# A change to a kernel

A Trainium2 kernel in raw Bass. Each change is traced through the code before it is run; then its result is given, and at the end why.

## The inputs

From the reference program:

~~~python
kernel_name = 'mk_xattn_ffn_d2_seqx_r8_d02bc0'
~~~

The reference program's inputs, by name, type and shape:

~~~text
x: float32 [64, 64, 256]
ctx_2048: float32 [64, 64, 256]
L0_xattn_Wq: float32 [64, 64]
L0_xattn_bq: float32 [64]
L0_xattn_Wk: float32 [64, 64]
L0_xattn_bk: float32 [64]
L0_xattn_Wv: float32 [64, 64]
L0_xattn_bv: float32 [64]
L0_xattn_Wo: float32 [64, 64]
L0_xattn_bo: float32 [64]
L0_ffn_W_router: float32 [256, 64]
L0_ffn_W_gate: float32 [64, 256, 96]
L0_ffn_W_up: float32 [64, 256, 96]
L0_ffn_W_down: float32 [64, 96, 256]
L1_xattn_Wq: float32 [64, 64]
L1_xattn_bq: float32 [64]
L1_xattn_Wk: float32 [64, 64]
L1_xattn_bk: float32 [64]
L1_xattn_Wv: float32 [64, 64]
L1_xattn_bv: float32 [64]
L1_ffn_router_weight: float32 [256, 64]
L1_ffn_gate_proj: float32 [64, 256, 96]
L1_ffn_up_proj: float32 [64, 256, 96]
L1_ffn_down_proj: float32 [64, 96, 256]
~~~

## The kernel

This version passes the check below. Parts that the changes do not touch are left out, as marked.

~~~python
from contextlib import ExitStack
import numpy as np
import concourse.bass as bass
from concourse import mybir
F32 = mybir.dt.float32
BF16 = mybir.dt.bfloat16
I32 = mybir.dt.int32
U32 = mybir.dt.uint32
ALU = mybir.AluOpType
ACT = mybir.ActivationFunctionType
AX = mybir.AxisListType
P = 128
B, C, T = 64, 64, 256
NH, HC = 8, 8
PAIRS = B // 2
TOKENS = B * C
E, I, K = 64, 96, 8
CAP = 2 * (512 * K) // E
TILES0 = TOKENS * K // P + E
UNITS = 16
HALF = 16
HALVES = 2
# ... lines 23 to 27 left out
MAXROW = 6 * HC
SCALE = float(HC) ** -0.5
# ... lines 30 to 42 left out
LAG = dict(load=0, comb=1, front=2, stack=3, smax=4, attn=5, back=6, route=7, place=8, post=9)
STEPS = PAIRS + LAG["post"]
FB = 8
PACK = 4
BITS = 6
# ... lines 48 to 52 left out
FULL = 6
PRODUCTS = (0, 1, 2, 3)
ADDED, TWO, ONE, ALL, MOMENTS = (4, 5, 7, 8), 6, 7, 9, (10, 11)
def units_of_products(s0):
    if s0 >= FULL:
        return PRODUCTS
    return (12, 13, 14, 15) if s0 == FULL - 2 else (8, 9, 10, 11)
def units_of_sum(s0):
    if s0 >= FULL:
        return ADDED, TWO, ONE, ALL, MOMENTS
    if s0 == FULL - 1:
# ... lines 64 to 74 stand in the diff
    def on(self, stage):
        return 0 <= self.s0 - LAG[stage] < PAIRS
    def buf(self, stage):
        return (self.s0 - LAG[stage]) % NB
    def pair(self, stage):
        return self.s0 - LAG[stage] + self.it * 3
    def n(self, stage, per=1, extra=None):
        t0 = self.s0 - LAG[stage] + PAIRS * self.L
        extra = per if extra is None else extra
        return self.it * (3 * per) + (per * t0 + extra)
    def nbuf(self, stage, per=16):
        b = self.buf(stage)
        uses = len([t for t in range(PAIRS) if t % NB == b])
        t0 = self.s0 - LAG[stage]
        return self.it * per + per * (uses * self.L + t0 // NB + 1)
    def n1(self, stage, per=1, extra=None):
        extra = per if extra is None else extra
        return self.it * (3 * per) + (per * (self.s0 - LAG[stage]) + extra)
    def nbuf1(self, stage, per=16):
        return self.it * per + per * ((self.s0 - LAG[stage]) // NB + 1)
# ... lines 95 to 112 stand in the diff
def row(t, n=P):
    return bass.ds(t * n, n)
def build(nc, x, ctx, tables, wts, out):
    stack = ExitStack()
    with stack:
        def sb(name, shape, dt=F32):
            return stack.enter_context(nc.sbuf_tensor(name, shape, dt))
        def sem(name):
            return stack.enter_context(nc.semaphore(name))
        def sems(name, n=NB):
# ... lines 123 to 132 left out
        psS = [stack.enter_context(nc.psum_tensor(f"psS{i}", [P, 512], F32)) for i in range(3)]
        psE = [stack.enter_context(nc.psum_tensor(f"psE{i}", [P, 512], F32)) for i in range(2)]
        psO = stack.enter_context(nc.psum_tensor("psO", [P, 512], F32))
        psM = [stack.enter_context(nc.psum_tensor(f"psM{i}", [P, 512], F32)) for i in range(2)]
        ident = sb("ident", [P, P])
# ... lines 138 to 153 left out
        row_all = sb("row_all", [P, PAIRS * K], I32)
        guard = sb("guard", [1, 1], I32)
        guard_f = sb("guard_f", [P, 4, E])
        top_all = sb("top_all", [P, PAIRS * K])
        w_all = sb("w_all", [P, PAIRS * K])
# ... lines 159 to 176 left out
        def ab(name, shape, dt=F32):
            return att.enter_context(nc.sbuf_tensor(name, shape, dt))
# ... lines 179 to 196 left out
        osb = ab("osb", [P, HALVES, T])
        rec = ab("rec", [P, 2, UNITS])
        nrm = ab("nrm", [P, 2, P])
# ... lines 200 to 233 left out
        def fb(name, shape, dt=F32):
            return ffn.enter_context(nc.sbuf_tensor(name, shape, dt))
# ... lines 236 to 247 left out
        rowd = fb("rowd", [P, PAIRS * K])
        expert_i = fb("expert_i", [P, PAIRS * K], I32)
        expert = fb("expert", [P, PAIRS * K])
# ... lines 251 to 268 left out
        s_qp, s_kp, s_qr, s_kr, s_qk = (sem(n) for n in ("s_qp", "s_kp", "s_qr", "s_kr", "s_qk"))
        s_p1, s_rem, s_p2, s_p3 = (sem(n) for n in ("s_p1", "s_rem", "s_p2", "s_p3"))
        s_score, s_max = sem("s_score"), sem("s_max")
        s_mhi, s_mT, s_mlo = sems("s_mhi", 2), sems("s_mT", 2), sems("s_mlo", 2)
        s_st, s_exp = sem("s_st"), sem("s_exp")
        s_pv, s_oev = sem("s_pv"), sem("s_oev")
        s_vp, s_v = sem("s_vp"), sem("s_v")
        s_ot, s_nrm = sems("s_ot", 2), sems("s_nrm", 2)
# ... lines 277 to 284 left out
        s_chain = sem("s_chain")
# ... lines 286 to 296 left out
            eng.drain().then_inc(s_bar, 1)
            eng.wait_ge(s_bar, 5 * k)
        def wait(eng, semaphore, value):
            if not isinstance(value, int) or value > 0:
                eng.wait_ge(semaphore, value)
        def hold(eng, semaphore, value):
            wait(eng, semaphore, value)
        def uses_of(b):
            return len([t for t in range(PAIRS) if t % NB == b])
        def last(st, stage, per=1, back=1):
# ... lines 307 to 313 stand in the diff
            if before:
                name, stage = before
                if name == "LIST":
                    pe.wait_ge(s_list, then.n1(stage))
                elif name == "NT" and st.L == 1:
                    pe.wait_ge(s_x1, then.n(stage))
                else:
                    pe.wait_ge(FREE[name], then.n(stage))
            return psM[at]
        def over_k(tile):
# ... lines 324 to 336 stand in the diff
            def __init__(self, layer, s0, it=0):
                self.L, self.s0, self.it = layer, s0, it
            def on(self, stage):
                return 0 <= self.s0 - FLAG[stage] < JOBS[self.L]
            def job(self, stage):
                return self.s0 - FLAG[stage] + self.it * FB
            def pair_job(self, stage):
                return (self.s0 - FLAG[stage]) // 2 + self.it * (FB // 2)
            def buf(self, stage, n=FB):
                return (self.s0 - FLAG[stage]) % n
            def n(self, stage, back=0):
                return self.it * FB + (self.s0 - FLAG[stage] + 1 - back + (JOBS[0] if self.L else 0))
            def nbuf0(self, stage, back=0):
                return self.it * 16 + 16 * ((self.s0 - FLAG[stage]) // FB + 1 - back)
        def slots(layer, body, look_up=None, before=None, aside=None, table=None):
            end = JOBS[layer] + FLAG["D"]
            table = {} if table is None else table
            for s in range(end):
# ... lines 355 to 358 left out
                body(Slot(layer, s), table)
                if aside and s // FB < PAIRS:
                    aside(s // FB, s % FB)
        def first_rows(table, s):
            lo, hi = len(table), min(s + 2 * FB - FLAG["gather"], TILES0)
            if lo < hi:
                _, values = nc.values_load_multi_w_load_instructions(
# ... lines 366 to 368 left out
        def experts(table, s):
            lo, hi = len(table), min(s + 2 * FB, TILES0)
            if lo < hi:
                _, words = nc.values_load_multi_w_load_instructions(
# ... lines 373 to 377 left out
        def load_weights(eng, layer, e):
            at = E - 1 - e
            eng.dma_start(wt[:, at, 0:4 * I], wts["gu"][layer][:, e, :]).then_inc(d_w[e // FB], 16)
            eng.dma_start(wt[0:I, at, 4 * I:WIDTH], wts["dn"][layer][:, e, :]).then_inc(d_w[e // FB], 16)
        def load_soon(sp, first, n):
            sp.wait_ge(s_max, UNITS * PAIRS)
            sp.wait_ge(s_exp, UNITS * PAIRS)
            sp.wait_ge(s_pv, 4 * PAIRS)
            for e in range(first, first + n):
                load_weights(sp, 0, e)
        def clear_end(eng, engine):
            eng.wait_ge(s_guard, 1)
            eng.wait_ge(d_zero, 16 * CLEARS)
            _, ends = nc.values_load_multi_w_load_instructions(
# ... lines 392 to 394 left out
        def sp_slot(st, first_row):
            sp = nc.sync
            if st.on("gather"):
# ... lines 398 to 400 left out
                if job >= ZERO_ODD and (job - ZERO_ODD) % ODD_EVERY == 0 and (job - ZERO_ODD) // ODD_EVERY <= PAIRS:
# ... lines 402 to 410 left out
        def by_channel(eng, dst, src):
            for c in range(HC):
                part = src.rearrange("(j c r) t -> c j r t", j=2, r=8)[c]
                eng.dma_start(dst[2 * HC * c:2 * HC * (c + 1), :], part).then_inc(d_table, 16)
        @block.sync
        def _(sp):
# ... lines 417 to 421 left out
            def load_x(st):
                b, t = st.buf("load"), st.pair("load")
                hold(sp, s_xn, last(st, "load", back=NB))
                sp.dma_start(xin[b][:, :], (x, x1_d)[st.L][row(t), :]).then_inc(d_x[b], 16)
            def load_ctx(st):
                b, t = st.buf("comb"), st.pair("comb")
                hold(sp, s_vp, last(st, "comb", back=NB))
                sp.dma_start(ctx_t[b][:, :], ctx[row(t), :]).then_inc(d_ctx[b], 16)
            load_x(Step(0, LAG["load"]))
            load_ctx(Step(0, LAG["comb"]))
# ... lines 432 to 444 left out
            def body(st):
                L = st.L
                first = L == 0 and st.s0 == 0
# ... lines 448 to 471 left out
                if st.on("attn"):
                    b = st.buf("attn")
                    for i, (part, made) in enumerate(((mhi[1], s_mhi[1]), (mlo[1], s_mlo[1]))):
                        sp.wait_ge(made, st.n("attn"))
# ... lines 476 to 503 left out
                if st.on("smax"):
                    b = st.buf("smax")
                    for i, (part, made) in enumerate(((mhi[0], s_mhi[0]), (mlo[0], s_mlo[0]))):
                        sp.wait_ge(made, st.n("smax"))
# ... lines 508 to 535 left out
        def _(pool):
# ... lines 537 to 555 left out
            def body(st):
# ... lines 557 to 585 left out
                def roots():
# ... lines 587 to 590 left out
                    if st.on("route"):
                        pool.wait_ge(s_mvr, st.n("route"))
# ... lines 593 to 637 left out
                else:
                    if 0 < st.s0 < FULL:
                        for k in range(AHEAD_OF_ROOTS, K):
                            gather(Step(1, st.s0 - 1), k, 0)
                    if st.s0 >= FULL:
                        for k in range(K):
                            gather(st, k, PACE[L][k])
                    elif st.s0 == FULL - 1:
# ... lines 646 to 649 left out
                    if st.s0 < FULL - 1:
                        for k in range(AHEAD_OF_ROOTS):
                            gather(st, k, 0)
                    elif st.s0 == FULL - 1:
# ... lines 654 to 671 left out
            for L in range(2):
# ... lines 673 to 677 left out
                if L == 1:
                    pool.wait_ge(d_zero, 16 * (CLEARS + PAIRS + 1))
# ... lines 680 to 688 left out
        def _(act):
# ... lines 690 to 693 left out
            def body(st):
                L = st.L
                def o_out(stage, half):
                    if not st.on(stage):
                        return
                    act.wait_ge(s_pv, st.n(stage, 4, 2 * half + 2))
                    if half == 0:
                        wait(act, s_ot[1], last(st, stage))
                    a.copy(osb[:, half, :], psO[:, half * T:(half + 1) * T]).then_inc(s_oev, 1)
                def max_rows(stage, h):
                    act.wait_ge(s_mT[h], st.n(stage))
                    before = Step(L, st.s0 - 1, st.it)
                    if before.s0 >= LAG[stage]:
                        act.wait_ge(d_max[h][before.buf(stage)], before.nbuf(stage, 32))
                    a.copy(mhi[h][:, :], psM[item_bank(L, f"mT{h}")][0:16, 0:P]).then_inc(s_mhi[h], 1)
                filled = L == 1 and st.s0 == FULL - 2
                for u in range(UNITS):
# ... lines 711 to 713 left out
                    if st.on("attn"):
                        act.wait_ge(s_st, st.n("attn", UNITS, u + 1))
                        if u % 4 == 0:
                            wait(act, s_pv, st.n("attn", 4, u // 4 - 2))
                        gr = (4 * (st.s0 - LAG["attn"]) + u // 4) % 3
# ... lines 719 to 721 left out
                    if L == 1 and u in products and st.on("comb"):
                        k = products.index(u)
# ... lines 724 to 727 left out
                    if L == 1 and u in (15 if filled else 7, 5) and st.on("front"):
                        b, i = st.buf("front"), 1 if u == 5 else 0
                        act.wait_ge((s_qp, s_kp)[i], st.n("front"))
                        wait(act, s_rem, last(st, "front", back=NB))
                        ps = psE[0] if filled and i == 0 else psM[item_bank(1, "QK"[i])]
                        a.activation(qk[b][:, i, :], ps[:, 0:T], ACT.Identity,
                                     bias=bias_c[:, 5 + i:6 + i]).then_inc((s_qr, s_kr)[i], 1)
                    if L == 1 and u == 10 and st.on("post"):
                        act.wait_ge(s_eq, st.n1("post"))
# ... lines 737 to 743 stand in the diff
                                     bias=bias[:, 7:8]).then_inc(s_nt, 1)
                    if u == 12:
                        o_out("attn", 0)
                    if u == 1 and st.on("attn"):
                        max_rows("attn", 1)
                    if u == (10, 11)[L] and st.on("route"):
# ... lines 750 to 760 stand in the diff
                                     scale=rstd[:, 0, 0:1]).then_inc(s_xn, 1)
                    if u == (6, 8)[L] and st.on("route"):
                        b = st.buf("route")
                        if L == 0:
                            wait(act, d_sent[b], lastbuf(st, "route", 16 * K))
                        else:
                            wait(act, d_xn[b], st.nbuf1("route") - 16)
                        a.activation(xr[b][:, 0:T], x1[b][:, :], ACT.Identity, bias=rstd[:, 1, 1:2],
                                     scale=rstd[:, 0, 1:2]).then_inc(s_xr, 1)
                    if u == 4 and st.on("smax"):
                        b = st.buf("smax")
                        act.wait_ge(s_vp, st.n("smax"))
                        if L == 1 and st.s0 == LAG["smax"]:
                            act.wait_ge(s_clear, 2)
                        wait(act, s_pv, last(st, "smax", 4, back=NB))
                        to = v[b][:, 0, 0, 0:1]
                        a.copy(bass.AP(to.tensor, to.offset, [list(to.ap[0]), [64, UNITS], [32 + HALF, 2], [1, HC]]),
                               psM[item_bank(L, "V")][:, 0:2 * P].rearrange("p (h o c) -> p h o c", o=2, c=HC))\
                         .then_inc(s_v, 1)
                    if u == (15 if filled else (11, 9)[L]) and st.on("front"):
                        b = st.buf("front")
                        act.wait_ge(s_qk if L == 0 else s_qr, st.n("front"))
                        wait(act, d_parts[b], lastbuf(st, "front", 16 * 6))
                        a.copy(parts[b][:, :, 0, :], qk[b][:, :, :]).then_inc(s_p1, 1)
                    if u == 13 and st.on("route"):
                        act.wait_ge(s_lgp, st.n("route"))
                        wait(act, s_mask, last(st, "route"))
                        wait(act, s_ex, last(st, "route"))
                        a.copy(logit[:, :], psM[item_bank(L, "LG")][:, 0:E]).then_inc(s_logit, 1)
                    if u == (15 if filled else 13) and st.on("front"):
# ... lines 791 to 793 left out
                    if u == 2 and st.on("place"):
                        b = st.buf("place")
                        if L == 1:
                            act.wait_ge(s_top, st.n("place"))
                            wait(act, s_ex, st.n("place", 1, 0))
                            a.mul(ntop[:, :], top[b][:, 0:1], -1.0).then_inc(s_ntop, 1)
                        act.wait_ge(s_ntop, st.n("place"))
                        wait(act, s_wk if L == 0 else s_wall, st.n1("place", 1, 0))
# ... lines 802 to 805 left out
            def slot_body(st, table):
# ... lines 807 to 818 left out
                if st.on("D") and st.L == 0:
                    act.wait_ge(s_yp, st.n("D"))
                    wait(act, d_y[st.buf("D")], st.nbuf0("D", 1))
                    a.copy(y[st.buf("D")], psM[st.buf("D", 2)][:, 0:T]).then_inc(s_y, 1)
            for L in range(2):
                steps(L, body)
                act.wait_ge((s_wk, s_wall)[L], PAIRS)
# ... lines 826 to 830 left out
        def _(dve):
            v_ = nc.vector
            class Chain:
                n, it, per = 0, 0, 0
                marks = {}
                def add(self, ins, name=None):
                    ins.then_inc(s_chain, 1)
                    self.n += 1
                    self.marks[name] = self.n
                def join(self, name=None):
                    n = self.marks[name] if name else self.n
                    if isinstance(self.it, int):
                        dve.wait_ge(s_chain, n)
                    else:
                        hold(dve, s_chain, self.it * self.per + n)
            ch = Chain()
# ... lines 847 to 863 left out
            v_.memset(pad[0:2 * 2 * HC, 0, :], 1.0).then_inc(s_pad, 1)
# ... lines 865 to 879 left out
            v_.scalar_tensor_tensor(tri0[:, :], ident[:, :], CHOSEN, tri[:, :], ALU.mult, ALU.add)
# ... lines 881 to 887 left out
            for i, (L, n) in enumerate(place_of):
# ... lines 889 to 897 left out
            def body(st):
                L, it = st.L, st.it
                def red(u):
                    b = st.buf("smax")
                    bg, tt = u // 2, u % 2
                    dve.wait_ge(s_score, st.n("smax", UNITS, u + 1))
                    v_.tensor_reduce(mx[b][:, bg // 4, :].rearrange("p (h r) -> p h r", h=2)[:, :, (bg % 4) * 2 + tt],
                                     psS[(UNITS * (st.s0 - LAG["smax"]) + u) % 3][:, :].rearrange("p (h s) -> p h s", h=2), AX.X, ALU.max, negate=True)\
                      .then_inc(s_max, 1)
                def split_max(stage, h):
                    dve.wait_ge(s_mhi[h], st.n(stage))
# ... lines 909 to 923 stand in the diff
                    b = st.buf("front")
                    ps = psM[item_bank(0, "QK"[i])]
                    dve.wait_ge((s_qp, s_kp)[i], st.n("front"))
                    wait(dve, s_qk, last(st, "front"))
                    v_.scalar_tensor_tensor(rope[:, 0, i, :], ps[:, 0:T], bias_c[:, 2 * i:2 * i + 1], cos[:, :],
                                            ALU.add, ALU.mult)
                    v_.scalar_tensor_tensor(rope[:, 1, i, :], ps[:, T:2 * T], bias_c[:, 2 * i + 1:2 * i + 2], sin[:, :],
                                            ALU.add, ALU.mult).then_inc((s_qr, s_kr)[i], 1)
                def add_row(st, k):
                    b = st.buf("comb")
# ... lines 934 to 941 left out
                def sums(st, u):
# ... lines 943 to 950 left out
                    if u == two:
                        dve.wait_ge(s_comb, st.n1("comb", 4))
                        ch.add(v_.tensor_tensor(ys[:, 0:2, :], ys[:, 0:2, :], ys[:, 2:4, :], ALU.add), "two")
                    if u == added[2]:
                        add_row(st, 6)
                    if u == one:
                        ch.join("two")
                        ch.add(v_.tensor_tensor(ys[:, 0, :], ys[:, 0, :], ys[:, 1, :], ALU.add), "one")
                    if u == added[3]:
                        add_row(st, 7)
                    if u == all_:
                        ch.join("one")
# ... lines 963 to 965 left out
                    if u == moments[0]:
                        dve.wait_ge(s_x2, st.n1("comb"))
                        ch.add(v_.bn_stats(stats[:, 0, :], x2[b][:, :]), "stats0")
                    if u == moments[1]:
                        if st.on("front") or st.on("route"):
                            dve.wait_ge(s_rstd, 4 * st.roots())
                        wait(dve, s_xn, last(st, "comb"))
                        ch.join("stats0")
                        v_.bn_aggr(mv[:, 0, :], stats[:, 0, :]).then_inc(s_mvx, 1)
                filled = L == 1 and st.s0 == FULL - 2
                for u in range(UNITS):
                    if st.on("smax"):
# ... lines 978 to 980 left out
                    if u == 3 and st.on("place"):
                        dve.wait_ge(s_rkp, st.n("place"))
                        wait(dve, s_tot, st.n("place", 1, 0))
                        now, left = (tally[(st.s0 - LAG["place"] + i) % 2] for i in range(2))
                        v_.tensor_tensor(now[:, :, :], psM[item_bank(L, "RK")][:, 0:2 * E].rearrange("p (h e) -> p h e", h=2),
                                         left[:, 1:2, :].broadcast_to((P, 2, E)), ALU.add).then_inc(s_tot, 1)
                    if u == 4 and st.on("place"):
                        b = st.buf("place")
                        dve.wait_ge(s_tot, st.n("place"))
                        v_.max(chosen[b][:, :], tally[(st.s0 - LAG["place"]) % 2][:, 0, :]).then_inc(s_chosen, 1)
                    if u == 5 and st.on("place") and L == 1:
                        b = st.buf("place")
                        dve.wait_ge(s_chosen, st.n("place"))
                        wait(dve, s_lhs, st.n1("place", 1, 0))
                        wait(dve, s_eq, st.n1("place", 1, 0))
                        ch.add(v_.tensor_tensor(ranks[:, :, :], chosen[b][:, :].bitcast(I32).unsqueeze(1).broadcast_to((P, 2, K)),
                                                fields[:, :, :], ALU.bitwise_and), "ranks")
                    if L == 1 and u == 8 and st.on("back"):
                        b = st.buf("back")
                        dve.wait_ge(s_ntp, st.n("back"))
                        dve.wait_ge(d_xres[b], st.nbuf("back"))
# ... lines 1002 to 1008 stand in the diff
                        wait(dve, s_hote, st.n1("post", 1, 0))
                        wait(dve, s_lsp, st.n1("post", 1, 0))
                        v_.tensor_tensor(hote[:, 0, :, :], over_k(expert_at), over_e(ranks[:, 1, :]), ALU.is_equal)\
                          .then_inc(s_eq, 1)
                    if u == 5 and st.on("place") and L == 0:
                        b = st.buf("place")
                        dve.wait_ge(s_chosen, st.n1("place"))
                        v_.tensor_scalar(row_all[:, row(st.pair("place"), K)], chosen[b][:, :], -CHOSEN, None, ALU.add)\
                          .then_inc(s_posi, 1)
                    if L == 1 and st.s0 >= FULL - 1:
                        sums(st, u)
                    if filled and u == 7:
                        split_max("smax", 0)
                        sums(Step(1, FULL - 3), 0)
                    if L == 1 and st.s0 < FULL - 1 and st.s0 != FULL - 3 and u == 15:
                        sums(st, 0)
                    if u == 4 and st.on("place"):
                        dve.wait_ge(s_ex, st.n("place"))
                        if L == 0:
                            ch.add(v_.tensor_reduce(den[:, 0:1], ex[:, 0:K], AX.X, ALU.add), "den")
                        else:
                            ch.add(v_.scalar_tensor_tensor(exm[:, :], ex[:, :], 1.0, mask[st.buf("place")][:, :], ALU.mult,
                                                           ALU.mult, accum_out=den[:, 0:1]), "den")
                    if u == 6 and st.on("place"):
                        ch.join("den")
                        ch.add(v_.reciprocal(den[:, 1:2], den[:, 0:1]), "inv")
                    if u == 9 and st.on("place"):
                        b = st.buf("place")
                        ch.join("inv")
                        if L == 0:
                            v_.tensor_scalar(w_all[:, row(st.pair("place"), K)], ex[:, 0:K], den[:, 1:2], None,
                                             ALU.mult).then_inc(s_wk, 1)
                        else:
                            v_.tensor_scalar(xr[b][:, T:T + E], exm[:, :], den[:, 1:2], None, ALU.mult)\
                              .then_inc(s_wall, 1)
                    if L == 0 and u == 4 and st.on("front"):
# ... lines 1045 to 1059 stand in the diff
                        v_.tensor_tensor(hotr[:, :, :], over_k(rank_at), over_e(ranks[:, 0, :], P), ALU.is_equal)\
                          .then_inc(s_lhs, 1)
                    if u == 2 and st.on("attn"):
                        split_max("attn", 1)
                    if L == 0 and u == 12 and st.on("back"):
                        b = st.buf("back")
                        dve.wait_ge(s_wo, st.n("back"))
                        dve.wait_ge(d_xres[b], st.nbuf("back"))
                        wait(dve, d_x1[b], lastbuf(st, "back"))
                        v_.scalar_tensor_tensor(x1[b][:, :], psM[item_bank(0, "WO")][:, 0:T], bias[:, 4:5], xres[b][:, :],
                                                ALU.add, ALU.add).then_inc(s_x1, 1)
                    if L == 1 and u == 15 and st.on("post"):
                        ps = psM[item_bank(1, "LIST")]
                        dve.wait_ge(s_lsp, st.n1("post"))
                        wait(dve, s_list, st.n1("post", 1, 0))
                        ch.add(v_.scalar_tensor_tensor(id_acc[:, :], ps[:, 0:E], float(P * st.pair("post")), id_acc[:, :],
                                                       ALU.mult, ALU.add), "ids")
                        ch.join("ids")
                        v_.tensor_tensor(id_acc[:, :], ps[:, E:2 * E], id_acc[:, :], ALU.add).then_inc(s_list, 1)
                    if u == 13 - 2 * L and st.on("back"):
                        b = st.buf("back")
                        dve.wait_ge(s_x1, st.n("back"))
                        wait(dve, s_xr, last(st, "back"))
                        ch.add(v_.bn_stats(stats[:, 1, :], x1[b][:, :]), "stats1")
                    if u == 14 and st.on("route"):
                        b = st.buf("route")
                        hold(dve, s_logit, st.n("route"))
                        v_.max(top[b][:, :], logit[:, :]).then_inc(s_top, 1)
                    if L == 0 and u == 9 and st.on("comb"):
                        b = st.buf("comb")
                        dve.wait_ge(d_x[b], st.nbuf("comb"))
                        ch.add(v_.bn_stats(stats[:, 0, :], xin[b][:, :]), "stats0")
                    if u == 14 and (st.on("front") or st.on("route")):
                        dve.wait_ge(s_rstd, 4 * st.roots())
                    if u == 14 and st.on("back"):
                        ch.join("stats1")
                        v_.bn_aggr(mv[:, 1, :], stats[:, 1, :]).then_inc(s_mvr, 1)
                    if L == 0 and u == 15 and st.on("comb"):
                        wait(dve, s_xn, last(st, "comb"))
                        ch.join("stats0")
                        v_.bn_aggr(mv[:, 0, :], stats[:, 0, :]).then_inc(s_mvx, 1)
                    if u == 15 and st.on("route"):
                        b = st.buf("route")
                        hold(dve, s_top, st.n("route"))
                        hold(dve, s_ex, last(st, "route"))
                        if L == 0:
                            v_.tensor_scalar(ntop[:, :], top[b][:, 0:1], -1.0, None, ALU.mult).then_inc(s_ntop, 1)
                        ch.add(v_.match_replace(rest[:, :], top[b][:, :], logit[:, :], -3.0e38), "rest")
                        ch.join("rest")
                        v_.tensor_tensor(mask[b][:, :], rest[:, :], logit[:, :], ALU.not_equal).then_inc(s_mask, 1)
                        if L == 0:
                            ch.add(v_.max_index(topi[b][:, :], top[b][:, :], logit[:, :]), "topi")
                    if u == 1 and st.on("place") and L == 0:
                        ch.join("topi")
                        v_.tensor_copy(top_all[:, row(st.pair("place"), K)], topi[st.buf("place")][:, :])
            def link(ins):
                ch.add(ins)
                ch.join()
            def clear_rows():
                full, spare_row, there, gap = (guard_f[:, i, :] for i in range(4))
                dve.wait_ge(s_tot, PAIRS)
# ... lines 1121 to 1129 left out
            def tiles_table():
# ... lines 1131 to 1138 left out
                v_.tensor_copy(cumT[:, :], psM[0][0:E, 0:P]).then_inc(s_r1, 1)
# ... lines 1140 to 1144 left out
                link(v_.tensor_copy(cnt[:, 3, :], psM[1][:, 0:E]))
# ... lines 1146 to 1163 left out
                for f in range(PACK - 1, 0, -1):
                    whole = tab_p[0:1, :] if f < PACK - 1 else tab_e[0:1, :, f]
                    ins = v_.scalar_tensor_tensor((tab_p if f > 1 else tabpack)[0:1, :], whole, float(1 << BITS),
# ... lines 1167 to 1169 left out
                ins.then_inc(s_r3, 1)
            def in_order(t, c):
# ... lines 1172 to 1174 left out
                if c == 1:
                    ins = v_.tensor_tensor(fhot[:, :, :], over_k(iota_e),
                                           expert[:, here].unsqueeze(2).broadcast_to((P, K, E)), ALU.is_equal)
                elif c == 2:
                    ins = v_.tensor_tensor(match[:, :, :], expert[:, here].unsqueeze(2).broadcast_to((P, K, K)),
                                           top_all[:, here].unsqueeze(1).broadcast_to((P, K, K)), ALU.is_equal)
                elif c == 3:
                    ins = v_.tensor_tensor(fhot[:, :, :], fhot[:, :, :], over_k(cnt[:, 5, :]), ALU.mult)
                elif c == 4:
                    ins = v_.tensor_tensor(match[:, :, :], match[:, :, :],
                                           w_all[:, here].unsqueeze(1).broadcast_to((P, K, K)), ALU.mult)
                elif c == 5:
                    ins = v_.tensor_reduce(rowd[:, here], fhot[:, :, :], AX.X, ALU.add)
                elif c == 6:
                    ins = v_.tensor_reduce(w_all[:, here], match[:, :, :], AX.X, ALU.add)
                else:
                    return
                ins.then_inc(s_match, 1)
            def all_rows():
                dve.wait_ge(s_match, 6 * PAIRS)
# ... lines 1195 to 1205 left out
            def slot_body(st, table):
# ... lines 1207 to 1226 left out
                if L == 1 and st.on("D"):
# ... lines 1228 to 1232 left out
                    v_.tensor_scalar(y[b], psM[st.buf("D", 2)][:, 0:T], wcol[b][:, 0:1], None, ALU.mult)\
# ... lines 1234 to 1252 left out
        def _(pe):
            m_ = nc.tensor
            barrier(pe, 1)
            def body(st):
                L = st.L
                def scores(u):
                    b, bg, tt = st.buf("smax"), u // 2, u % 2
                    if u == 0:
                        pe.wait_ge(d_stack[b], st.nbuf("smax", 16 * 4))
                    wait(pe, s_max, st.n("smax", UNITS, u - 2))
                    m_.matmul(psS[(UNITS * (st.s0 - LAG["smax"]) + u) % 3][:, :], q2[b][:, bg, tt * P:(tt + 1) * P], k2[b][:, bg, :],
                              start=True, stop=True).then_inc(s_score, 1)
                def scores_t(u):
                    b, bg, hh = st.buf("attn"), unit_at(u) // 2, unit_at(u) % 2
                    if L == 1 and st.s0 == FULL - 1 and u == 0:
                        pe.wait_ge(s_qr, st.n("front", 1, 0))
                    if u % 8 == 0:
                        pe.wait_ge(d_max[u // 8][b], st.nbuf("attn", 32))
                    wait(pe, s_exp, st.n("attn", UNITS, u - 1))
                    ring = u % 2
                    for i in range(2):
                        ins = m_.matmul(psE[ring][:, i * T:(i + 1) * T],
                                        k2[b][:, bg, hh * T + i * P:hh * T + (i + 1) * P], q2[b][:, bg, :],
                                        start=True, stop=True)
                    ins.then_inc(s_st, 1)
                def values(stage, q):
# ... lines 1279 to 1281 left out
                    gr = (4 * (st.s0 - LAG[stage]) + q) % 3
                    pe.wait_ge(s_exp, st.n(stage, UNITS, 4 * q + 4))
                    pe.wait_ge(s_v, st.n(stage))
                    half, second = q // 2, q % 2
                    if not second:
                        wait(pe, s_oev, st.n(stage, 2, half))
                    for i in range(2):
                        for j in range(4):
                            ins = m_.matmul(psO[32 * j:32 * j + 32, half * T:(half + 1) * T],
                                            v[b][:, i, unit_at(4 * q + j), :], prob[gr][:, j, i * T:(i + 1) * T],
                                            start=(i + second == 0), stop=(i + second == 2))
                    ins.then_inc(s_pv, 1)
                def product(item, stage, ready, terms, done, n=T):
                    for semaphore, value in ready:
                        pe.wait_ge(semaphore, value)
                    ps = psE[0] if item == "Q" and L == 1 and st.s0 == FULL - 2 else bank(pe, st, item)
                    for i, (lhs, rhs) in enumerate(terms):
                        if rhs is None:
                            w = lhs.shape[1] if len(lhs.shape) == 2 else 32
                            ins = m_.transpose(ps[0:w, i * P:(i + 1) * P], lhs, ident[:, :])
                        else:
                            ins = m_.matmul(ps[:, i * n:(i + 1) * n], lhs, rhs, start=True, stop=True)
                    ins.then_inc(done, 1)
                def q_rows(st):
                    b = st.buf("front")
                    product("Q", "front", [(s_xn, st.n("front"))],
                            [(wbd[L][n][:, :], xn[b][:, :]) for n in ("qr", "q")[L]], s_qp)
                for u in range(UNITS):
                    if st.on("smax"):
                        scores(u)
                    if st.on("attn"):
                        scores_t(u)
                    if u == 1 and st.on("attn"):
                        product("mT1", "attn", [(s_max, st.n("attn", UNITS))],
                                [(mx[st.buf("attn")][:, 1, :], None)], s_mT[1])
                    if u == 2 and st.on("place"):
                        b = st.buf("place")
                        product("RK", "place", [(s_mask, st.n("place"))],
# ... lines 1320 to 1326 stand in the diff
                    if u == 4 and st.on("front"):
                        b = st.buf("front")
                        product("K", "front", [(d_ctx[b], st.nbuf("front"))],
                                [(wbd[L][n][:, :], ctx_t[b][:, :]) for n in ("ks", "k")[L]], s_kp)
                    if u == 3 and st.on("smax"):
# ... lines 1332 to 1345 stand in the diff
                        b = st.buf("route")
                        product("XT", "route", [(s_xr, st.n("route"))],
                                [(xr[b][:, i * P:(i + 1) * P], None) for i in range(2)], s_xtp)
                    if u == 12 and st.on("back") and L == 0:
                        product("WO", "back", [(s_nt, st.n("back"))], [(wbd[0]["o"][:, :], nt[:, :])], s_wo)
                    if u == 15 and st.on("front") and L == 1 and st.s0 == FULL - 2:
                        q_rows(st)
                    if u == 13 and st.on("route"):
                        pe.wait_ge(s_xT, st.n("route"))
                        ps = bank(pe, st, "LG")
                        for i in range(2):
                            ins = m_.matmul(ps[:, 0:E], xT[:, i, :], wr[L][:, i, :], start=(i == 0), stop=(i == 1))
                        ins.then_inc(s_lgp, 1)
                    if u == 14 and st.on("post") and L == 1:
                        pe.wait_ge(s_lhs, st.n1("post"))
                        pe.wait_ge(s_hote, st.n1("post"))
                        ps = bank(pe, st, "LIST")
                        for k in range(K):
                            ins = m_.matmul(ps[:, 0:2 * E], hotr[:, k, :], hote[:, :, k, :],
                                            start=(k == 0), stop=(k == K - 1))
                        ins.then_inc(s_lsp, 1)
            def slot_body(st, table):
                if st.on("X"):
                    b, i = st.buf("X"), st.buf("X", 2)
                    pe.wait_ge((d_xt, d_xg)[st.L][b], st.nbuf0("X"))
                    for c in range(2):
                        ins = m_.transpose(psS[i][:, c * P:(c + 1) * P], xg[b][:, c * P:(c + 1) * P], ident[:, :])
                    ins.then_inc(s_xp, 1)
                if st.on("GU"):
                    i = st.buf("GU", 2)
                    pe.wait_ge(s_xgT, st.n("GU"))
                    for c in range(2):
                        ins = m_.matmul(psE[i][:, 0:2 * I], xgT[i][:, c, :],
                                        weights_of(st, "GU", table, P, 2 * I * c, 2 * I),
                                        start=(c == 0), stop=(c == 1))
                    ins.then_inc(s_gup, 1)
                if st.on("H"):
                    i = st.buf("H", 2)
                    pe.wait_ge(s_hid, st.n("H"))
                    m_.transpose((psS[2], psO)[i][0:I, 0:P], hid[i][:, :], ident[:, :]).then_inc(s_hp, 1)
                if st.on("D"):
# ... lines 1387 to 1389 left out
                    m_.matmul(psM[i][:, 0:T], hT[i][:, :],
                              weights_of(st, "D", table, I, 4 * I, T),
                              start=True, stop=True).then_inc(s_yp, 1)
            def weights_of(st, stage, table, rows, first, n):
                at = E - 1 - st.job(stage) if st.L == 1 else table[st.s0 - FLAG[stage]]
                return wt[0:rows, bass.ds(at, 1), first:first + n].rearrange("p o n -> p (o n)")
            for L in range(2):
                steps(L, body)
                if L == 0:
                    pe.wait_ge(s_r1, 1)
                    m_.transpose(psM[0][0:E, 0:P], cnt[:, 2, :], ident[:, :]).then_inc(s_r2, 1)
                    pe.wait_ge(s_r1, 2)
                    m_.matmul(psM[1][:, 0:E], cumT[:, :], tri_f[:, :], start=True, stop=True).then_inc(s_r2, 1)
                    pe.wait_ge(s_r3, 1)
                    for w, column in enumerate((3, 1)):
                        for c in range(3):
                            ins = m_.matmul(psM[w][0:1, c * P:(c + 1) * P], owner[:, column, c:c + 1], ident[:, :],
                                            start=True, stop=True)
                    ins.then_inc(s_r2, 1)
# ... lines 1409 to 1414 left out
def rotary_tables():
    half = HC // 2
    inv = (np.float32(1.0) / np.float32(10000.0) ** (np.arange(0, HC, 2, dtype=np.float32) / np.float32(HC)))
# ... lines 1418 to 1422 left out
    return tuple(np.ascontiguousarray(np.broadcast_to(a[None, :, None, :], (2, HC, 8, T)).reshape(P, T))
                 for a in (cos, sin))
def kernel(**inputs):
# ... lines 1426 to 1428 left out
    def stacked(w, roll=0):
        w = np.roll(w.reshape(4, 2, HC, -1), roll, axis=2)
        return w.transpose(3, 1, 2, 0).reshape(C, C)
    def stacked_bias(b, roll=0):
        b = np.roll(b.reshape(4, 2, HC), roll, axis=2).transpose(1, 2, 0)
# ... lines 1434 to 1449 left out
    for L, (g, u, d) in enumerate((("L0_ffn_W_gate", "L0_ffn_W_up", "L0_ffn_W_down"),
                                   ("L1_ffn_gate_proj", "L1_ffn_up_proj", "L1_ffn_down_proj"))):
# ... lines 1452 to 1465 left out
~~~

## The check

Each version is built for the chip and then run in the instruction-level simulator with its race detector on. The run must end, and the outputs must be finite and agree with the reference within bounds. A version can fail by a data race, a semaphore race, a deadlock, NaN or inf, wrong values, a read of memory that it has not written, or a refusal by the build. The simulator fills memory that was never written with NaN and refuses most reads of bytes that still belong to an earlier tile.

## Change 1, to the kernel above

~~~diff
--- before.py
+++ after.py
@@ -64,11 +64,14 @@
         return (10, 11, 13, 14), 12, 13, 15, (15, 15)
     return (0,) * 4, 0, 0, 0, (0, 0)
 AHEAD_OF_ROOTS = 5
-MISC = {
-    layer: [("mT1", "attn"), ("RK", "place"), ("V", "smax"), ("K", "front"), ("OT0", "back"), ("OT1", "back"),
-            ("Q", "front"), ("NT", "back"), ("mT0", "smax"), ("XT", "route"), *last]
-    for layer, last in enumerate(((("WO", "back"), ("LG", "route")), (("LG", "route"), ("LIST", "post"))))
-}
+MISC = (
+    (("mT1", "attn", 0), ("RK", "place", 1), ("V", "smax", 0), ("K", "front", 1), ("Q", "front", 0),
+     ("OT", "back", 1), ("NT", "back", 0), ("mT0", "smax", 1), ("XT", "route", 0), ("WO", "back", 0),
+     ("LG", "route", 1)),
+    (("mT1", "attn", 0), ("RK", "place", 1), ("V", "smax", 0), ("K", "front", 1), ("OT0", "back", 0),
+     ("OT1", "back", 1), ("Q", "front", 0), ("NT", "back", 1), ("mT0", "smax", 0), ("XT", "route", 1),
+     ("LG", "route", 0), ("LIST", "post", 1)),
+)
 class Step:
     def __init__(self, layer, s0, it=0):
         self.L, self.s0, self.it = layer, s0, it
@@ -95,18 +98,19 @@
     def roots(self):
         return self.s0 - LAG["front"] + 1 + self.L * (STEPS - LAG["front"] - 2)
     def before(self, item):
-        names = [name for name, _ in MISC[self.L]]
-        i = names.index(item)
-        bank, s = i % 2, self.s0
+        at = [bank for name, _, bank in MISC[self.L] if name == item][0]
+        shared = [(name, stage) for name, stage, bank in MISC[self.L] if bank == at]
+        i, s = [name for name, _ in shared].index(item), self.s0
         while s >= 0:
-            i -= 2
+            i -= 1
             if i < 0:
-                i, s = i + len(names), s - 1
-            if (self.L, s, names[i]) == (1, FULL - 2, "Q"):
+                i, s = i + len(shared), s - 1
+            name, stage = shared[i]
+            if (self.L, s, name) == (1, FULL - 2, "Q"):
                 continue
-            if 0 <= s - LAG[MISC[self.L][i][1]] < PAIRS and s >= 0:
-                return bank, MISC[self.L][i], Step(self.L, s, self.it)
-        return bank, None, None
+            if s >= 0 and 0 <= s - LAG[stage] < PAIRS:
+                return at, (name, stage), Step(self.L, s, self.it)
+        return at, None, None
 def steps(layer, body):
     for s in range(STEPS):
         body(Step(layer, s))
@@ -307,7 +311,7 @@
             return st.n(stage, per, per * (1 - back))
         def lastbuf(st, stage, per=16):
             return st.nbuf(stage, per) - per
-        FREE = dict(mT0=s_mlo[0], mT1=s_mlo[1], V=s_v, OT0=s_nrm[0], OT1=s_nrm[1], Q=s_qr, K=s_kr,
+        FREE = dict(mT0=s_mlo[0], mT1=s_mlo[1], V=s_v, OT=s_nrm[1], OT0=s_nrm[0], OT1=s_nrm[1], Q=s_qr, K=s_kr,
                     NT=s_nt, WO=s_x1, XT=s_xT, LG=s_logit, RK=s_tot, LIST=s_list)
         def bank(pe, st, item):
             at, before, then = st.before(item)
@@ -324,13 +328,15 @@
             return tile[:, :].unsqueeze(1).broadcast_to((P, K, tile.shape[1]))
         def over_e(tile, n=E):
             return tile.unsqueeze(2).broadcast_to((P, K, n))
-        def head_cols(tile, o, n):
-            return tile[:, 0:2 * P].rearrange("p (h r) -> p h r", r=HALF)[:, :, o:o + n]
+        def head_cols(L, h, o, n):
+            tile = psM[item_bank(L, ("OT", f"OT{h}")[L])]
+            first = (h, 0)[L] * 2 * P
+            return tile[:, first:first + 2 * P].rearrange("p (h r) -> p h r", r=HALF)[:, :, o:o + n]
         def ones_of(b, o):
             to = v[b][:, 0, o, HALF * o + HC:HALF * o + HC + 1]
             return bass.AP(to.tensor, to.offset, [list(to.ap[0]), [64, UNITS], [1, 1]])
         def item_bank(L, name):
-            return [n for n, _ in MISC[L]].index(name) % 2
+            return [at for n, _, at in MISC[L] if n == name][0]
         FLAG = dict(idx=0, gather=4, X=8, GU=9, H=10, D=11)
         JOBS = (TILES0, E)
         class Slot:
@@ -737,7 +743,7 @@
                         a.mul(hote[:, 1, :, :], hote[:, 0, :, :], part1[:, 0:1]).then_inc(s_hote, 1)
                     if u == 3:
                         o_out("back", 1)
-                    if L == 0 and u == 8 and st.on("back"):
+                    if L == 0 and u == 9 and st.on("back"):
                         act.wait_ge(s_ntp, st.n("back"))
                         wait(act, s_wo, last(st, "back"))
                         a.activation(nt[:, :], psM[item_bank(0, "NT")][:, 0:T], ACT.Identity,
@@ -750,11 +756,11 @@
                         act.wait_ge(s_xtp, st.n("route"))
                         wait(act, s_lgp, last(st, "route"))
                         a.copy(xT[:, :, :].rearrange("p c t -> p (c t)"), psM[item_bank(L, "XT")][:, 0:2 * P]).then_inc(s_xT, 1)
-                    if u == 9 and st.on("smax"):
+                    if u == (10, 9)[L] and st.on("smax"):
                         max_rows("smax", 0)
-                    if u == (14 if filled else 6) and (st.on("front") or st.on("route")):
+                    if u == (14 if filled else (4, 6)[L]) and (st.on("front") or st.on("route")):
                         act.wait_ge(s_rstd, 4 * st.roots())
-                    if u == (14 if filled else 6) and st.on("front"):
+                    if u == (14 if filled else (4, 6)[L]) and st.on("front"):
                         b = st.buf("front")
                         wait(act, s_qp, last(st, "front", back=NB))
                         a.activation(xn[b][:, :], (xin, x2)[L][b][:, :], ACT.Identity, bias=rstd[:, 1, 0:1],
@@ -909,15 +915,13 @@
                     v_.tensor_tensor(mlo[h][:, :], psM[item_bank(L, f"mT{h}")][0:16, 0:P], mhi[h][:, :], ALU.subtract)\
                       .then_inc(s_mlo[h], 1)
                 def invert(h):
-                    ps = psM[item_bank(L, f"OT{h}")]
                     dve.wait_ge(s_ot[h], st.n("back"))
-                    ch.add(v_.reciprocal(rec[:, h, :], head_cols(ps, 8, 1).rearrange("p h o -> p (h o)")), f"rec{h}")
+                    ch.add(v_.reciprocal(rec[:, h, :], head_cols(L, h, 8, 1).rearrange("p h o -> p (h o)")), f"rec{h}")
                 def normalise(h):
-                    ps = psM[item_bank(L, f"OT{h}")]
                     wait(dve, s_ntp, last(st, "back"))
                     ch.join(f"rec{h}")
                     r = rec[:, h, :]
-                    v_.tensor_tensor(nrm[:, h, :].rearrange("p (h c) -> p h c", c=HC), head_cols(ps, 0, HC),
+                    v_.tensor_tensor(nrm[:, h, :].rearrange("p (h c) -> p h c", c=HC), head_cols(L, h, 0, HC),
                                      bass.AP(r.tensor, r.offset, [list(r.ap[0]), [1, UNITS], [0, HC]]),
                                      ALU.mult).then_inc(s_nrm[h], 1)
                 def rotate(i):
@@ -1002,7 +1006,7 @@
                         wait(dve, d_x1[b], lastbuf(st, "back"))
                         v_.scalar_tensor_tensor(x1[b][:, :], psM[item_bank(1, "NT")][:, 0:T], bias[:, 8:9],
                                                 xres[b][:, :], ALU.add, ALU.add).then_inc(s_x1, 1)
-                    if u == 10 and st.on("smax") and not filled:
+                    if u == (11, 10)[L] and st.on("smax") and not filled:
                         split_max("smax", 0)
                     if u == 1 and st.on("post") and L == 1:
                         ch.join("ranks")
@@ -1045,15 +1049,18 @@
                         if st.s0 == LAG["front"]:
                             dve.wait_ge(d_table, 16 * 3 * HC)
                         rotate(1)
-                    if u == 5 and st.on("back"):
+                    if L == 0 and u == 6 and st.on("front"):
+                        rotate(0)
+                    if u == (7, 5)[L] and st.on("back"):
                         invert(0)
-                    if u == 6 and st.on("back"):
+                    if u == (7, 6)[L] and st.on("back"):
+                        if L == 0:
+                            invert(1)
                         normalise(0)
-                        invert(1)
+                        if L == 1:
+                            invert(1)
                     if u == 7 and st.on("back"):
                         normalise(1)
-                    if L == 0 and u == 7 and st.on("front"):
-                        rotate(0)
                     if u == 0 and st.on("post") and L == 1:
                         ch.join("ranks")
                         wait(dve, s_lsp, st.n1("post", 1, 0))
@@ -1320,7 +1327,7 @@
                                 [(tri0[:, :], mask[b][:, :]), (ones[:, :], mask[b][:, :])], s_rkp, E)
                     if u == 2:
                         values("back", 3)
-                    if u == 7 and st.on("front") and not (L == 1 and st.s0 == FULL - 2):
+                    if u == (5, 7)[L] and st.on("front") and not (L == 1 and st.s0 == FULL - 2):
                         q_rows(st)
                     if u in (7, 11, 15):
                         values("attn", (u - 7) // 4)
@@ -1332,14 +1339,22 @@
                         b = st.buf("smax")
                         product("V", "smax", [(d_ctx[b], st.nbuf("smax"))],
                                 [(ctx_t[b][:, i * P:(i + 1) * P], wbd[L]["v"][:, :]) for i in range(2)], s_vp, P)
-                    if u in (5, 6) and st.on("back"):
+                    if L == 0 and u == 6 and st.on("back"):
+                        pe.wait_ge(s_oev, st.n("back", 2))
+                        ps = bank(pe, st, "OT")
+                        for h in range(2):
+                            for half in range(HALVES):
+                                ins = m_.transpose(ps[:, (2 * h + half) * P:(2 * h + half + 1) * P],
+                                                   osb[:, half, h * P:(h + 1) * P], ident[:, :])
+                            ins.then_inc(s_ot[h], 1)
+                    if L == 1 and u in (5, 6) and st.on("back"):
                         h = u - 5
                         product(f"OT{h}", "back", [(s_oev, st.n("back", 2))],
                                 [(osb[:, half, h * P:(h + 1) * P], None) for half in range(HALVES)], s_ot[h])
-                    if u == 8 and st.on("back"):
+                    if u == (9, 8)[L] and st.on("back"):
                         product("NT", "back", [(s_nrm[0], st.n("back")), (s_nrm[1], st.n("back"))],
                                 [(nrm[:, h, :], None) for h in range(2)], s_ntp)
-                    if u == 9 and st.on("smax"):
+                    if u == (10, 9)[L] and st.on("smax"):
                         product("mT0", "smax", [(s_max, st.n("smax", UNITS, 8))],
                                 [(mx[st.buf("smax")][:, 0, :], None)], s_mT[0])
                     if u == 10 and st.on("route"):
~~~

### Trace

1. Hunks in order.
 - `MISC` becomes tuples of (name, stage, bank). Layer 0 gets one item `OT` in bank 1, and Q, NT, mT0 and XT move.
 - `before` walks only the items of one bank.
 - `FREE` gains `OT=s_nrm[1]`.
 - `head_cols` takes the layer and head and picks columns of `psM`. `item_bank` reads the bank field.
 - Scalar engine, layer 0: the nt copy moves from u=8 to 9, `max_rows("smax", 0)` from 9 to 10, the xn write from 6 to 4.
 - `invert`/`normalise` use the new `head_cols`.
 - Vector engine, layer 0: `split_max("smax", 0)` moves to u=11, `rotate(0)` to 6, both inverts and `normalise(0)` to 7.
 - Tensor engine, layer 0: Q at u=5, four transposes into one bank at u=6 with `s_ot[0]` and `s_ot[1]`, NT at 9, mT0 at 10.

2. Layer 1 order. The old bank was `i % 2` over twelve names: mT1 0, RK 1, V 0, K 1, OT0 0, OT1 1, Q 0, NT 1, mT0 0, XT 1, LG 0, LIST 1. The new tuple holds the same values, and the walk within a bank equals the old `i -= 2` because twelve is even. The skip of (1, FULL - 2, "Q") remains. Layer 1 is unchanged.

3. Layer 0 bank order against issue order. Bank 0 is mT1(1), V(3), Q(5), NT(9), XT(10), WO(12). Bank 1 is RK(2), K(4), OT(6), mT0(10), LG(13). The numbers are the u of issue on the tensor queue, and both lists rise. So `before` names the true predecessor. OT, for instance, waits on K through `s_kr` in the same step.

4. Can the new order hang? The xn write at u=4 waits `s_rstd`, whose moments come from the vector engine's u=14 and 15 of the preceding step. Q at u=5 waits for that xn. `rotate(0)` at vector u=6 waits `s_qp` from tensor u=5, and tensor u=5 asks `s_max` only for reds 0 to 2. OT at tensor u=6 waits `s_oev` for 2 per pair, given by `o_out("back", 1)` at scalar u=3, and `s_kr` from `rotate(1)` at u=4. The vector engine at u=7 waits for OT. NT at u=9 waits both `s_nrm` and, for bank 0, `s_qr` from vector u=6. Each edge goes back to a lower u.

5. Later part of the step. The scalar engine copies NT at u=9. At u=10 the tensor engine issues mT0 (needs `s_max` for 8 units, and `s_nrm[1]` for bank 1), then XT (bank 0, `s_nt` from scalar u=9). The scalar queue at u=10 takes the XT copy and `max_rows`, both already issuable. `split_max` at vector u=11 needs `s_mhi[0]` from there. LG at 13 waits `s_mlo[0]`, WO at 12 waits `s_xT`. No cycle among the printed waits. The body of the roots block is left out, so its own waits stay unseen.

6. Addresses. `head_cols(0, h, ...)` begins at `h * 2 * P`: head 0 covers columns 0–255, head 1 covers 256–511. The writes go to `(2 * h + half) * P`: columns 0 and 128 for h=0, 256 and 384 for h=1. They agree and fill exactly 512 fp32, one 2 KiB bank. A float32 transpose into PSUM from SBUF operands is legal. Values and bounds are right.

7. Release of OT. `FREE["OT"]` is `s_nrm[1]`. On the vector queue the order is `invert(0)`, `invert(1)`, `normalise(0)`, `normalise(1)`. The last one increments on completion behind the others in a strict FIFO, and `ch.join` covers both reciprocals. mT0 therefore cannot enter bank 1 before all four readers are through. Closed.

8. Are readers kept out while the bank is still being filled? The writer reads:
 `for h in range(2): for half in range(HALVES): ins = m_.transpose(ps[:, ...]...)` and then, inside the h loop, `ins.then_inc(s_ot[h], 1)`.
 Take the first pair in `back`: s0 = 6, t0 = 0, so `st.n("back")` = 1. The tensor engine transposes into columns 0–127 and 128–255, and the second of these raises `s_ot[0]` to 1. It then issues transposes into 256–383 and 384–511, with no wait between, and the last raises `s_ot[1]` to 1.

9. The vector engine at u=7 runs `invert(0)`: `dve.wait_ge(s_ot[0], st.n("back"))`, met at value 1, then the reciprocal reads `head_cols(L, 0, 8, 1)`, columns within 0–255 of psM[1]. Its wait says nothing of `s_ot[1]`. The wait on `s_ot[1]` stands in `invert(1)`, which comes after this read. Red 7's apart, no earlier vector wait covers the h=1 transposes: `rotate(0)` waits `s_qp`, issued before OT. Could red 7 close it?

10. At u=7 the vector engine first does the red (while `smax` is on) with `dve.wait_ge(s_score, st.n("smax", UNITS, u + 1))`, if the call in the left-out lines 978–980 is made at each u. Score 7 is issued by the tensor queue at u=7, after the OT transposes of u=6. Matmuls complete in program order, so such a wait would order `invert(0)` after both heads. The red for u=7 could thus hide the window while `smax` is on. What value is awaited there is in the left-out lines, though `red(u)` is defined by unit.

11. `smax` is on for s0 - 4 in 0..31, i.e. s0 4 to 35; `back` for s0 6 to 37. In steps s0 = 36 and 37 `smax` is off while `back` is on. At s0 = 36 `scores(u)` and the reds are absent. `front` (2 to 33) is off too, so no `rotate`. `attn` ends at s0 = 36. `split_max("attn", 1)` at u=2 waits on `s_mhi[1]`, older than OT. `place` (8 to 39) at u=3, 4 and 6 waits `s_rkp`, `s_ex` and its own chain, all from RK at u=2 or before. Nothing orders the h=1 transposes against `invert(0)` there.

12. At s0 = 36, `st.n("back")` = 31, and at s0 = 37 it is 32. After `s_ot[0]` reaches that count, the tensor engine writes columns 256–511 of psM[1] while the vector engine may read columns 0–255 of the same bank on the same partitions. The Trainium skill's PSUM page says a tensor-engine write and a vector-engine read on one bank and quadrant collide whatever the columns, and asks for semaphores by bank. Disjoint columns do not help.

13. Does the kernel elsewhere lean on such overlap? psO also holds two halves in one bank, but `values` at q=2 waits `s_oev` for half 0's copy before writing half 1. That wait keeps the bank exclusive though the columns differ. The new OT bank lacks its counterpart.

14. Weighing. Addresses, bank release, layer 1 and the wait cycle hold in the printed lines. The fault is the early `s_ot[0]` increment on a shared bank: covered by the red at u=7 in the middle steps if lines 978–980 call it so, uncovered in the tail steps s0 = 36 and 37 of layer 0. No wait orders those accesses, so the forecast is a PSUM bank conflict between `invert(0)` and the second head's transposes.

Verdict before the run: it fails with a data race (chance of passing: 14 in 100).

### Result

The version failed with a data race.

~~~text
PsumBankConflict: PSUM bank conflict (core 0): DVE READ(psM1) and the earlier PE WRITE(psM1) both use PSUM bank 7, partitions 0-31, and nothing orders them: the earlier instruction is PE instruction #3154 and engine DVE is only synchronized with PE instructions through #3152.
Prior Instruction I-33695 :  PE Matmult out=[dt.float32@psM1_set+384:[[512, 128], [1, 128]]] in=[dt.float32@ident_set:[[128, 128], [1, 128]], dt.float32@osb_set+384:[[512, 128], [1, 128]]] start_tensor_calc=True stop_tensor_calc=True is_transpose=True tile_size=(128, 128) tile_position=(0, 0)  update:S[s_ot1]++1
Current Instruction I-21254 : DVE Reciprocal wait:S[s_ot0]>=31 out=[dt.float32@rec_set:[[32, 128], [1, 16]]] in=[dt.float32@psM1_set+8:[[512, 128], [16, 16]]]  update:S[s_chain]++1
~~~

## Trying a fix

Steps 8 to 12 found this fault: `invert(0)` waits only for `s_ot0`>=31, while PE #3154 writes psM1 from 384 and raises `s_ot1`. At layer 0, `invert(0)` must wait for `s_ot[1]` first; its own call site leaves layer 1 alone.

~~~diff
--- before.py
+++ after.py
@@ -1053,4 +1053,6 @@
                         rotate(0)
                     if u == (7, 5)[L] and st.on("back"):
+                        if L == 0:
+                            dve.wait_ge(s_ot[1], st.n("back"))
                         invert(0)
                     if u == (7, 6)[L] and st.on("back"):
~~~

The last of the four transposes raises `s_ot[1]`, so its count puts all writes of the shared bank before the first reciprocal. `invert(1)` already awaits the same count directly afterwards, and the transposes await nothing that lies between, so no cycle is added. The remaining risk is a second conflict or a wait in left-out lines, such as the roots, that the first error hid. Chance of passing: 88 in 100.

The patched version passed the check.

The pass confirms that the wait on `s_ot[1]` closes the conflict, at s0 = 37 too, and that it brings no deadlock; the patched version was not run on a chip. The patch cures the fault. It gives up the overlap of head 0's reciprocal with head 1's transposes, which the shared bank forbids. The wait inside `invert(h)` could be mended instead, by choosing `s_ot[1]` at layer 0.

## Why change 1 failed

The deciding rule is the one on the Trainium skill's PSUM page: guard by bank and quadrant, not by address. Before the change OT0 and OT1 lay in banks 0 and 1, so a wait per head sufficed. One wait on the last transpose is enough because matmuls complete in program order. A run on a chip would go wrong if the accesses overlapped in time: the page gives `PSUM_COLLISION`, status 1004, and wrong data for colliding reads (not run).

The trace in hindsight. The forecast was right. Steps 8 and 9 found the early increment on a shared bank, and steps 11 and 12 placed it at s0 = 36 with the count that the report shows.

Step 10 rested on left-out lines for the call of `red(u)`. That the first report comes only at s0 = 36 makes the cover by score 7 likely. The failing run stopped there, so the same gap at s0 = 37 never showed in it. The no-deadlock reading of steps 4 and 5, also partly on unseen lines, is borne out by the patched version, which keeps that schedule and adds one wait.

To carry over. When two PSUM results that had separate banks are packed into one, order each reader against every tensor write into the same bank and quadrant, even where the columns differ. Either the reader waits for the last write, as in the patch, or the later write waits for the reader, as `values` does for psO. Check the tail steps too, where the waits of another stage stop covering the gap.
